# A change to a kernel

A Trainium2 kernel in raw Bass. Each change is traced through the code before it is run; then its result is given, and at the end why.

## The inputs

The reference program's inputs, by name, type and shape:

~~~text
L0_attn_x: float32 [4, 512, 256]
L0_attn_wq: float32 [256, 256]
L0_attn_bq: float32 [256]
L0_attn_wk: float32 [256, 256]
L0_attn_bk: float32 [256]
L0_attn_wv: float32 [256, 256]
L0_attn_bv: float32 [256]
L0_attn_wg: float32 [256, 256]
L0_attn_bg: float32 [256]
L0_attn_wo: float32 [256, 256]
L0_attn_bo: float32 [256]
L0_attn_gn_w: float32 [256]
L0_attn_gn_b: float32 [256]
L0_attn_gamma: float32 [16]
L0_ffn_gate_kernel: float32 [256, 8]
L0_ffn_w0_kernel: float32 [8, 256, 512]
L0_ffn_w1_kernel: float32 [8, 256, 512]
L0_ffn_wo_kernel: float32 [8, 512, 256]
L0_c: float32 [4, 256]
L0_wmod: float32 [256, 1536]
~~~

## The kernel

This version passes the check below. Parts that the changes do not touch are left out, as marked.

~~~python
from contextlib import ExitStack
import concourse.bass as bass
from concourse import mybir
F32 = mybir.dt.float32
I32 = mybir.dt.int32
U32 = mybir.dt.uint32
ALU = mybir.AluOpType
ACT = mybir.ActivationFunctionType
AX = mybir.AxisListType
P = 128
B, S, D = 4, 512, 256
H, DH = 16, 16
FT = D // P
HPT = H // FT
NC = S // P
NTOK = B * S
E, F = 8, 512
KF = F // P
TOPK = 2
EPS = 1e-5
COMB, TOK, BAT, ROW = D, D + E, D + E + 1, D + E + 2
META = ROW - D
# ... lines 23 to 28 stand in the diff
TAIL = [("st0", "dve"), ("h2T0", "act"), ("h2T1", "act"), ("logits", "dve"), ("st1", "dve"), ("rank", "dve"),
        ("st2", "dve"), ("gn", "dve"), ("wo01", "dve"), ("wo23", "dve")]
LATER = ("h2T0", "h2T1", "logits", "rank")
CREDIT = 2
class Ring:
    def __init__(self, items, banks, full, drained, later=()):
        self.names = [n for n, _ in items]
        self.who = [w for _, w in items]
        self.banks, self.full, self.drained, self.later = banks, full, drained, later
    def round(self, b, name):
        return b + 1 if name in self.later else b
    def bank(self, name):
        return self.banks[self.names.index(name) % 2]
    def filled(self, b, name):
        return self.round(b, name) * len(self.names) + (self.names.index(name) + 1)
    def drains(self, b, name):
        return self.count(self.round(b, name), self.names.index(name))
# ... lines 46 to 54 left out
def adaln_block(nc, x, wq, bq, wk, bk, wv, bv, wg, bg, wo, bo, gn_w, gn_b, gamma,
                gate_k, w0, w1, wo_e, c, wmod, out):
    ctx = ExitStack()
    with ctx:
        def sb(name, shape, dt=F32):
            return ctx.enter_context(nc.sbuf_tensor(name, shape, dt))
# ... lines 61 to 63 left out
        routed = nc.dram_tensor("routed", [PAD_ROW + P, ROW], F32, kind="Internal").ap()
        gb_dram = nc.dram_tensor("gb_dram", [B, D], F32, kind="Internal").ap()
        gsc_dram = nc.dram_tensor("gsc_dram", [B, 3 * D], F32, kind="Internal").ap()
        xs = sb("xs", [P, B * NC, D])
        wq_s, wk_s, wv_s, wg_s, wo_s = (sb(n, [P, FT, D]) for n in ("wq_s", "wk_s", "wv_s", "wg_s", "wo_s"))
# ... lines 69 to 76 left out
        ident, tri, ones, blk, blkavg = (sb(n, [P, P]) for n in ("ident", "tri", "ones", "blk", "blkavg"))
# ... lines 78 to 80 left out
        ebase_i, ebase = sb("ebase_i", [P, E], I32), sb("ebase", [P, E])
        tokid = sb("tokid", [P, B * NC], I32)
        batid = sb("batid", [P, B * NC], I32)
        tmpl = sb("tmpl", [P, ROW])
        saT, ca1T = sb("saT", [P, FT, B]), sb("ca1T", [P, FT, B])
        gsc = sb("gsc", [P, B, 3 * D])
        dmask = sb("dmask", [P, H, P])
# ... lines 88 to 92 left out
        hT = sb("hT", [P, FT, S])
# ... lines 94 to 98 left out
        sm = sb("sm", [P, 4, 4 * P])
# ... lines 100 to 107 left out
        h2 = sb("h2", [P, NC, ROW])
        h2T = hT
# ... lines 110 to 118 left out
        carry = sb("carry", [P, NC + 1, E])
        pos, posk, posf = sb("pos", [P, NC, E]), sb("posk", [P, 2, NC, E]), sb("posf", [P, 2, NC])
        idx = sb("idx", [P, 2, NC], I32)
        cnt, cnti, tls, stc, enc, bas = (sb("cnt", [E, 1]), sb("cnti", [E, 1], I32), sb("tls", [E, 1]),
# ... lines 123 to 143 stand in the diff
        def sems(names):
            return [sem(n) for n in names.split()]
        c_in, wmod_in, small_in, w_in, wo_in, we_in, gsc_in = sems("c_in wmod_in small_in w_in wo_in we_in gsc_in")
        x_in = sems("x_in0 x_in1 x_in2 x_in3")
        const_zero, const_ready, tmpl_ready, dve_const = sems("const_zero const_ready tmpl_ready dve_const")
        setup_chain, ln1_chain, front_chain, tail_chain, table_chain = sems(
            "setup_chain ln1_chain front_chain tail_chain table_chain")
        tanh_c, silu_ready, setup_pe, modT_ready, modrow_ready, bgh_ready, setup_done = sems(
            "tanh_c silu_ready setup_pe modT_ready modrow_ready bgh_ready setup_done")
        gb_out, gsc_out, tmpl_out = sems("gb_out gsc_out tmpl_out")
        var1, rstd1, xn_ready, qd_ready, qx_pool, qx_act, z_ready = sems(
            "var1 rstd1 xn_ready qd_ready qx_pool qx_act z_ready")
# ... lines 156 to 166 stand in the diff
        added, added_ok, pool_passed, dve_passed = sems("added added_ok pool_passed dve_passed")
        SMALL, CONSTS = 16 * 10, 12
        N_FRONT_CHAIN, N_TAIL_CHAIN = 4, 45
        def row_loads(i, s):
            if isinstance(i, int):
                return i // 2 + 1
            return loop_loads[0] + s // 2 + 1
# ... lines 174 to 190 stand in the diff
        x_v = x.rearrange("b (t p) d -> b p t d", p=P)
        out_v = out[0:NTOK, :].rearrange("(b t p) d -> b p t d", p=P, t=NC)
        wk_v = lambda w: w.rearrange("(k p) n -> p k n", p=P)
        col = lambda v: v.rearrange("(k p) -> p k", p=P)
# ... lines 195 to 200 stand in the diff
            for s, v in pairs:
                eng.wait_ge(s, v)
            eng.sem_inc(passed, 1)
# ... lines 204 to 209 left out
        def _(sp):
# ... lines 211 to 233 left out
            sp.wait_ge(tmpl_ready, 1)
            sp.dma_start(routed[PAD_ROW:PAD_ROW + P, :], tmpl[:, :]).then_inc(tmpl_out, 16)
            sp.wait_ge(setup_pe, 3)
# ... lines 237 to 263 stand in the diff
        @block.gpsimd
        def _(pool):
            g = nc.gpsimd
            for t, value in ((ident[:, :], 0.0), (tri[:, :], 1.0), (blk[:, :], 1.0), (hmask[:, :], 1.0),
                             (tmpl[:, :], 0.0)):
                last = g.memset(t, value)
            last.then_inc(const_zero, 1)
# ... lines 271 to 302 left out
            def group_power(b):
                wait(pool, tail.drains(b, "gn"))
                power(grs[:, :], gve[:, :], FT, grstd)
            def modulate(b):
                pool.wait_ge(var2, b + 1)
                power(rs2[:, :], ve2[:, :], NC, rstd2)
                hv = h2[:, :, 0:D]
                pool.wait_ge(h2n_ready, NC * b + NC)
                g.tensor_tensor(hv, hv, gsc[:, bass.ds(b, 1), 2 * D:3 * D].broadcast_to([P, NC, D]),
                                ALU.mult).then_inc(h2m_ready, 1)
                pool.wait_ge(h2m_ready, b + 1)
                g.tensor_tensor(hv, hv, gsc[:, bass.ds(b, 1), D:2 * D].broadcast_to([P, NC, D]),
                                ALU.add).then_inc(h2_ready, 1)
            def scatter(b, tiles):
                if 0 in tiles:
                    settle(pool, [(idx_ready, b + 1), (row_ready, b + 1)], pool_passed)
                for t in tiles:
                    for k in range(TOPK):
                        g.indirect_dma_start(routed, bass.IndirectOffsetOnAxis(ap=idx[:, k, t:t + 1], axis=0),
                                             h2[:, t, :], None).then_inc(scattered, 16)
            def scatter_done(b):
                pool.wait_ge(scattered, 16 * (TOPK * NC) * b + 16 * (TOPK * NC))
                pool.sem_inc(h2_free, 1)
# ... lines 326 to 336 left out
            with pool.Fori(0, B - 1) as b:
# ... lines 338 to 341 left out
                expand_q(b + 1, 2)
                scatter(b, (0,))
# ... lines 344 to 360 stand in the diff
                settle(pool, [(y_done, i + 3)], pool_passed)
                g.indirect_dma_start(out, bass.IndirectOffsetOnAxis(
                    ap=meta[s % 4][:, TOK - D:TOK - D + 1].bitcast(I32), axis=0), ey[s % 2], None,
# ... lines 364 to 376 stand in the diff
            a = nc.scalar
            act.wait_ge(c_in, 16)
            a.activation(c_t, c_s, ACT.Tanh, scale=0.5).then_inc(tanh_c, 1)
# ... lines 380 to 406 left out
            def expand_q(b, c):
# ... lines 408 to 410 left out
                for h in range(HPT):
                    a.activation(qx[:, 1, h * P:(h + 1) * P], qT[:, 1, c * P:(c + 1) * P], ACT.Copy,
                                 scale=hmask[:, h:h + 1]).then_inc(qx_act, 1)
            def group_normed(b):
                act.wait_ge(gn_ab, b + 1)
                for ft in range(FT):
                    a.activation(ro[:, ft, :], ret[ft][:, :], ACT.Identity, scale=gA[:, ft:ft + 1],
                                 bias=gB[:, ft:ft + 1]).then_inc(ro_ready, 1)
# ... lines 419 to 425 stand in the diff
            act.sem_inc(tail.drained["act"], CREDIT + 2)
            act.sem_inc(front.drained["act"], CREDIT)
            act.sem_inc(ro_ready, 2)
# ... lines 429 to 438 left out
            with act.Fori(0, B - 1) as b:
# ... lines 440 to 448 left out
                h2_features(b)
                top_tanh(b)
# ... lines 451 to 459 stand in the diff
                act.wait_ge(dn_full, i + 1)
                a.copy(eit[s % 2], ps[5][:, :].rearrange("p (k n) -> p k n", k=KF)).then_inc(it_act, 1)
# ... lines 462 to 474 stand in the diff
            class Chain:
                def __init__(self, s, per):
# ... lines 477 to 479 left out
                def inc(self, ins):
                    ins.then_inc(self.s, 1)
                    self.k += 1
                def value(self):
                    return self.s, self.b * self.per + self.k
                def wait(self):
                    dve.wait_ge(*self.value())
                def link(self, ins):
                    self.inc(ins)
                    self.wait()
# ... lines 490 to 577 left out
            def gates_and_rows(b):
# ... lines 579 to 584 left out
                for n, t0 in (("v01", 0), ("v23", 2)):
                    dve.wait_ge(front.full, front.filled(b, n))
                    for t in range(2):
                        ins = v.tensor_tensor(heads(vx[:, t0 + t, :], H // 2),
# ... lines 589 to 601 left out
            def chunk_dve(b, c, between=None):
                if c < NC - 1:
# ... lines 604 to 611 left out
                    if c:
# ... lines 613 to 615 left out
                        for ft in range(FT):
                            v.scalar_tensor_tensor(out=state[:, ft, :], in0=state[:, ft, :],
                                                   scalar=qdec[:, ft, P:P + 1], in1=stt[:, ft, :],
                                                   op0=ALU.mult, op1=ALU.add).then_inc(state_up, 1)
                for g in range(4):
# ... lines 621 to 623 left out
                    v.tensor_tensor(sm[:, g, :], sc[n % 2][:, :],
                                    dmask[:, 4 * g:4 * g + 4, :].rearrange("p h n -> p (h n)"),
                                    ALU.mult).then_inc(masked, 1)
                    if g == 1 and between is not None:
                        between()
            def group_norm(b):
                tl.start(b)
                settle(dve, [(pv_done, grp(b, 4 * NC) + 4)], dve_passed)
                for ft in range(FT):
                    tl.inc(v.bn_stats(gst[:, ft, :], ret[ft][:, :]))
                settle(dve, [tl.value()], dve_passed)
                tl.inc(v.bn_aggr(gmv[:, 0, :], gst[:, 0, :]))
# ... lines 636 to 638 left out
                tl.link(v.tensor_copy(gav[:, :, :], gb_[:, 0:2 * FT].rearrange("p (k m) -> p k m", k=FT)))
                tl.link(v.tensor_tensor(gd[:, :], gmv[:, :, 0], gav[:, :, 0], ALU.subtract))
                v.tensor_tensor(gd2[:, :], gd[:, :], gd[:, :], ALU.mult).then_inc(gn_dev, 1)
                dve.wait_ge(tail.full, tail.filled(b, "gn"))
                v.scalar_tensor_tensor(out=gve[:, :], in0=gb_[:, 8:8 + FT], scalar=EPS, in1=gav[:, :, 1],
                                       op0=ALU.add, op1=ALU.add).then_inc(tail.drained["dve"], 1)
                dve.wait_ge(grstd, b + 1)
                tl.link(v.scalar_tensor_tensor(out=gA[:, :], in0=grs[:, :], scalar=0.5, in1=gnw_s[:, :],
# ... lines 647 to 658 stand in the diff
                    tl.link(v.tensor_tensor(att, att, bo_bc[:, :].unsqueeze(1).broadcast_to([P, 2, D]), ALU.add))
                    tl.link(v.tensor_tensor(att, att, gsc[:, bass.ds(b, 1), 0:D].broadcast_to([P, 2, D]), ALU.mult))
                    xv = xs[:, bass.ds(NC * b + t0, 2), :]
                    v.tensor_tensor(xv, xv, att, ALU.add).then_inc(tail.drained["dve"], 1)
                settle(dve, [tail.drains(b, "wo23")], dve_passed)
                norm_stats(tl, NC * b, NC, 0, st2, mv2, ve2, var2)
            def second_norm(b):
                dve.wait_ge(rstd2, b + 1)
                dve.wait_ge(h2_free, b + 1)
                for t in range(NC):
                    v.tensor_scalar(h2[:, t, 0:D], tile_of_x(NC * b + t), mv2[:, t, 0:1], rs2[:, t:t + 1],
                                    ALU.subtract, ALU.mult).then_inc(h2n_ready, 1)
            def choose(b):
                dve.wait_ge(tail.full, tail.filled(b, "logits"))
                v.tensor_copy(lg[:, :, :], tail.bank("logits")[:, 0:NC * E].rearrange("p (t e) -> p t e", e=E))\
# ... lines 674 to 723 left out
            dve.sem_inc(tail.drained["dve"], 1)
            dve.wait_ge(rstd1, 2)
            dve.wait_ge(gsc_in, 16)
            with dve.Fori(0, B - 1) as b:
                chunk_dve(b, 2)
# ... lines 729 to 734 stand in the diff
                chunk_dve(b + 1, 0)
# ... lines 736 to 779 stand in the diff
                dve.wait_ge(added_ok, i + 1)
# ... lines 781 to 799 stand in the diff
                const = isinstance(i, int)
                if not (const and not 0 <= i - 1 < N_TILES):
                    hidden(i - 1, s - 1)
                if not (const and not 0 <= i - 2 < N_TILES):
                    weighted(i - 2, s - 2)
                if not (const and not 0 <= i + 1 < N_TILES):
# ... lines 806 to 813 stand in the diff
            pe.wait_ge(silu_ready, 1)
            pe.wait_ge(const_ready, CONSTS)
            for k in range(FT):
                last = tr(ps[4][:, k * B:(k + 1) * B], c_t[:, k * P:(k + 1) * P], ident[0:B, 0:B])
            last.then_inc(setup_pe, 1)
            pe.wait_ge(silu_ready, 2)
            pe.wait_ge(wmod_in, 16)
            for m in range(2 * FT):
                for k in range(FT):
                    last = mm(ps[5][:, m * B:(m + 1) * B], wmod_s[:, k, m * P:(m + 1) * P], siluT[:, k, :],
# ... lines 824 to 850 left out
            def rows_v_k(b):
                for n, t0 in (("v01", 0), ("v23", 2)):
                    wait(pe, front.free(b, n))
                    for t in range(2):
                        for k in range(FT):
                            last = mm(front.bank(n)[:, t * D:(t + 1) * D], hT[:, k, (t0 + t) * P:(t0 + t + 1) * P],
                                      wv_s[:, k, :], start=k == 0, stop=k == FT - 1)
                    last.then_inc(front.full, 1)
                wait(pe, front.drains(b, "k1"))
                for n, c0, m in (("kd01", 0, 2), ("kd2", 2, 1)):
                    wait(pe, front.free(b, n))
                    for c in range(m):
                        for ft in range(FT):
                            last = tr(front.bank(n)[:, c * D + ft * P:c * D + (ft + 1) * P],
                                      kT[:, ft, (c0 + c) * P:(c0 + c + 1) * P], ident[:, :])
                    last.then_inc(front.full, 1)
            def chunk_pe(b, c):
                cs = slice(c * P, (c + 1) * P)
                if c == 0:
                    pe.wait_ge(ro_ready, 2 * b + 2)
                    pe.wait_ge(qd_ready, 2 * b + 2)
                    wait(pe, front.drains(b, "kd2"))
                else:
                    if c == 1:
                        wait(pe, tail.drains(b, "st0"))
                        if isinstance(b, int) and b == 0:
                            pe.sem_inc(tail.full, 3)
# ... lines 878 to 882 left out
                if c < NC - 1:
                    n = f"st{c}"
                    wait(pe, tail.free(b, n))
                    for ft in range(FT):
                        last = mm(tail.bank(n)[:, ft * P:(ft + 1) * P], kd[:, c, ft * P:(ft + 1) * P],
                                  heads(vx[:, c, ft * D:(ft + 1) * D], HPT // 2), start=True, stop=True)
                    last.then_inc(tail.full, 1)
                for g in range(4):
# ... lines 891 to 893 left out
                    elif g == 2:
                        pe.wait_ge(qx_act, NC * HPT * b + HPT * (c + 1))
                    pe.wait_ge(masked, grp(b, n) + 1)
                    mm(sc[n % 2][:, :], kT[:, ft, cs], qx[:, ft, (g % 2) * 512:(g % 2 + 1) * 512],
                       start=True, stop=True).then_inc(scored, 1)
                for g in range(4):
                    n, ft = 4 * c + g, g // 2
                    pe.wait_ge(masked, grp(b, n) + (1 + 2))
                    for i in range(4):
                        j, q = (4 * (g % 2) + i) // 2, i % 2
                        at = ft * D + j * 4 * DH + q * 2 * DH
                        last = mm(ret[ft][32 * j:32 * j + 32, cs], vx[:, c, at:at + 2 * DH],
                                  sm[:, g, i * P:(i + 1) * P], start=c == 0 and q == 0, stop=q == 1,
                                  skip_group_check=True)
                    last.then_inc(pv_done, 1)
            def average(b):
                pe.wait_ge(gn_stat, b + 1)
                wait(pe, tail.free(b, "gn"))
                mm(tail.bank("gn")[:, 0:2 * FT], blkavg[:, :], gmv[:, :, :].rearrange("p k m -> p (k m)"),
                   start=True, stop=True).then_inc(gn_full, 1)
            def average_dev(b):
                pe.wait_ge(gn_dev, b + 1)
                mm(tail.bank("gn")[:, 8:8 + FT], blkavg[:, :], gd2[:, :], start=True, stop=True)\
                    .then_inc(tail.full, 1)
            def out_rows(b):
                pe.wait_ge(prod_ready, 2 * b + 2)
                for n, t0 in (("wo01", 0), ("wo23", 2)):
                    wait(pe, tail.free(b, n))
                    for t in range(2):
                        for k in range(FT):
# ... lines 924 to 937 stand in the diff
                    for k in range(FT):
                        last = mm(tail.bank("logits")[:, t * E:(t + 1) * E], h2T[:, k, t * P:(t + 1) * P],
                                  gate_s[:, k, :], start=k == 0, stop=k == FT - 1)
                last.then_inc(tail.full, 1)
            def rank(b):
                wait(pe, tail.free(b, "rank"))
                pe.wait_ge(msk_ready, b + 1)
                mv = msk[:, :, :].rearrange("p t e -> p (t e)")
                mm(tail.bank("rank")[:, 0:NC * E], tri[:, :], mv, start=True, stop=True)
                mm(tail.bank("rank")[:, 64:64 + NC * E], ones[:, :], mv, start=True, stop=True).then_inc(tail.full, 1)
# ... lines 948 to 959 left out
            with pe.Fori(0, B - 1) as b:
# ... lines 961 to 964 left out
                wait(pe, front.drains(b + 1, "hT1"))
# ... lines 966 to 968 left out
                out_rows(b)
                project(b + 1, "k", wk_s, [1])
# ... lines 971 to 1007 stand in the diff
                    last = tr(ps[4][:, k * P:(k + 1) * P], rows[s % 2][:, k * P:(k + 1) * P], ident[:, :])
# ... lines 1009 to 1015 stand in the diff
                pe.wait_ge(in_done, 2 * i + 6)
                pe.wait_ge(it_act, i + 1)
                for k in range(KF):
# ... lines 1019 to 1050 stand in the diff
def kernel(**inputs):
    import numpy as _np
# ... lines 1053 to 1065 left out
~~~

## The check

Each version is built for the chip and then run in the instruction-level simulator with its race detector on. The run must end, and the outputs must be finite and agree with the reference within bounds. A version can fail by a data race, a semaphore race, a deadlock, NaN or inf, wrong values, a read of memory that it has not written, or a refusal by the build. The simulator fills memory that was never written with NaN and refuses most reads of bytes that still belong to an earlier tile.

## Change 1, to the kernel above

~~~diff
--- before.py
+++ after.py
@@ -23,6 +23,8 @@
 REGION = NTOK + P
 PAD_ROW = E * REGION
 N_TILES = (NTOK * TOPK + E * (P - 1)) // P
+EARLY = 10
+assert EARLY <= ((B - 1) * S * TOPK - E * (P - 1)) // P
 WE = FT * F * 2 + KF * D
 FRONT = [("hT0", "act"), ("hT1", "act"), ("q0", "act"), ("q1", "act"), ("k0", "act"), ("k1", "act"),
          ("g0", "act"), ("g1", "act"), ("v01", "dve"), ("v23", "dve"), ("kd01", "dve"), ("kd2", "dve")]
@@ -123,21 +125,25 @@
                                          sb("stc", [E, 1]), sb("enc", [E, 1]), sb("bas", [E, 1]))
         ecol_i, ecol, tile_i, tile_f = (sb("ecol_i", [E, 1], I32), sb("ecol", [E, 1]),
                                         sb("tile_i", [E, N_TILES], I32), sb("tile_f", [E, N_TILES]))
-        ge, ine, row0 = (z[0:E, 0, 64 * u:64 * u + N_TILES] for u in range(3))
-        tab = z[0:E, 1, 0:2 * N_TILES].rearrange("e (a n) -> e a n", a=2)
-        tabi = sb("tabi", [1, 2, N_TILES], I32)
+        ge, ine, row0 = (hT[0:E, 0, 64 * u:64 * u + N_TILES] for u in range(3))
+        tab = hT[0:E, 1, 0:2 * N_TILES].rearrange("e (a n) -> e a n", a=2)
+        tabi = [sb(f"tabi{u}", [1, 2, N_TILES], I32) for u in range(2)]
+        base0, tlf, done = sb("base0", [E, 1]), sb("tlf", [E, 1]), sb("done", [E, 1])
         padr, padi = sb("padr", [1, E]), sb("padi", [1, E], I32)
-        rows = [h2[:, 0, :], h2[:, 1, :]]
+        rows = [w[:, :, :].rearrange("p k n -> p (k n)")[:, 0:ROW] for w in (wq_s, wk_s)]
         rT = [xn[:, 2 * u, :].rearrange("p (k n) -> p k n", k=FT) for u in range(2)]
         eth = [sm[:, u, :] for u in range(2)]
-        ein = [sm[:, 2 + u, :] for u in range(2)]
+        ein = [dmask[:, 4 * u:4 * u + 4, :].rearrange("p h n -> p (h n)") for u in range(2)]
         eit = [qx[:, u, 0:F].rearrange("p (k n) -> p k n", k=KF) for u in range(2)]
-        ey = [hT[:, u, 0:D] for u in range(2)]
-        gbr = [hT[:, u, D:2 * D] for u in range(2)]
+        ey = [wg_s[:, u, :] for u in range(2)]
+        gbr = [wv_s[:, u, :] for u in range(2)]
         meta = [sb(f"meta{u}", [P, META]) for u in range(4)]
         ps = [ctx.enter_context(nc.psum_tensor(f"ps{i}", [P, 512], F32)) for i in range(8)]
         ret = [ps[0], ps[1]]
         sc = [ps[2], ps[3]]
+        up_ps = [[ps[2], ps[3]], [ps[0], ps[1]]]
+        down_ps = [ps[6][:, 0:D], ps[6][:, D:2 * D]]
+        table_ps = ps[4][:, D:2 * D]
         front = Ring(FRONT, [ps[4], ps[5]], sem("front_full"), {"act": sem("front_act"), "dve": sem("front_dve")})
         tail = Ring(TAIL, [ps[6], ps[7]], sem("tail_full"), {"act": sem("tail_act"), "dve": sem("tail_dve")},
                     LATER)
@@ -156,11 +162,12 @@
         scored, masked, pv_done, state_up = sems("scored masked pv_done state_up")
         gn_stat, gn_full, gn_dev, grstd, gn_ab, ro_ready, prod_ready = sems(
             "gn_stat gn_full gn_dev grstd gn_ab ro_ready prod_ready")
-        x2_out, var2, rstd2, h2n_ready, h2m_ready, h2_ready, row_ready = sems(
-            "x2_out var2 rstd2 h2n_ready h2m_ready h2_ready row_ready")
+        x2_out, x2_last, var2, rstd2, h2n_ready, h2m_ready, h2_ready, row_ready = sems(
+            "x2_out x2_last var2 rstd2 h2n_ready h2m_ready h2_ready row_ready")
         vd_ready, vt_ready, msk_ready, idx_ready, scattered, h2_free = sems(
             "vd_ready vt_ready msk_ready idx_ready scattered h2_free")
-        pad_ready, pad_out, tls_ready, table_pe, tab_ready = sems("pad_ready pad_out tls_ready table_pe tab_ready")
+        pad_ready, pad_early, pad_out, tls_ready, table_pe, tab_ready = sems(
+            "pad_ready pad_early pad_out tls_ready table_pe tab_ready")
         row_in, gbr_in = sems("row_in0 row_in1"), sems("gbr_in0 gbr_in1")
         rt_full, rt_dve, row_used, up0_full, up1_full, th_done, in_done, it_full, it_act, dn_full, y_done = sems(
             "rt_full rt_dve row_used up0_full up1_full th_done in_done it_full it_act dn_full y_done")
@@ -174,17 +181,20 @@
         def gbr_value(i, s):
             return gbr_in[s % 2], 16 * row_loads(i, s)
         loop_loads = [None]
-        def run_steps(eng, step):
-            lead = 2
-            loops = (N_TILES - 1 - lead) // 4
-            for i in range(lead):
+        def run_steps(eng, step, first=0):
+            loops = (N_TILES - 1 - EARLY) // 4
+            for i in range(first, EARLY):
                 step(i, i)
+            if eng is not nc.scalar:
+                eng.wait_ge(tab_ready, 4)
             with eng.Fori(0, loops) as j:
                 loop_loads[0] = 2 * j
-                for s in range(lead, lead + 4):
+                for s in range(EARLY, EARLY + 4):
                     step(4 * j + s, s)
-            for i in range(lead + 4 * loops, N_TILES + 2):
+            for i in range(EARLY + 4 * loops, N_TILES + 2):
                 step(i, i)
+        def table(i):
+            return tabi[0] if isinstance(i, int) and i < EARLY else tabi[1]
         def heads(ap, pairs):
             base = [list(d) for d in ap.ap]
             return bass.AP(ap.tensor, ap.offset, [base[0], [4 * DH, pairs], [3 * DH, 2], [1, DH]])
@@ -195,6 +205,8 @@
         wmod_v = wk_v(wmod)
         we_v = [(0, w0, FT, F), (FT * F, w1, FT, F), (2 * FT * F, wo_e, KF, D)]
         w0e = lambda e, k: we[:, e, k * F:(k + 1) * F]
+        def h2T_bank(b, ft):
+            return ps[7] if isinstance(b, int) and b == B - 1 else tail.bank(f"h2T{ft}")
         def wait(eng, pair):
             eng.wait_ge(pair[0], pair[1])
         def settle(eng, pairs, passed):
@@ -237,27 +249,38 @@
             sp.wait_ge(gb_out, 16)
             load_expert(E - 2)
             load_expert(E - 1)
-            with sp.Fori(0, B) as b:
+            def store_x(b, done_sem):
                 wait(sp, tail.drains(b, "wo23"))
                 sp.dma_start(out_v[bass.ds(b, 1)].rearrange("b p t d -> p (b t) d"),
-                             xs[:, bass.ds(b * NC, NC), :]).then_inc(x2_out, 16)
-            sp.wait_ge(pad_ready, 1)
-            for e in range(E):
-                r = sp.value_load(padi[0:1, e:e + 1], min_val=0, max_val=PAD_ROW - P)
-                sp.dma_start(routed[bass.ds(r, P), :], tmpl[:, :]).then_inc(pad_out, 16)
+                             xs[:, bass.ds(b * NC, NC), :]).then_inc(done_sem, 16)
+            with sp.Fori(0, B - 1) as b:
+                store_x(b, x2_out)
+            def load_rows(i, s):
+                r = sp.value_load(table(i)[0:1, 0, bass.ds(i, 1)], min_val=0, max_val=PAD_ROW)
+                sp.wait_ge(row_used, i + 1)
+                sp.dma_start(rows[s % 2], routed[bass.ds(r, P), :]).then_inc(row_in[s % 2], 16)
             sp.wait_ge(tab_ready, 2)
+            sp.wait_ge(h2_free, B)
+            for i in range(EARLY):
+                load_rows(i, i)
+                if i == 2:
+                    store_x(B - 1, x2_last)
+                if i == 7:
+                    sp.wait_ge(pad_ready, 1)
+                    for e in range(E):
+                        r = sp.value_load(padi[0:1, e:e + 1], min_val=0, max_val=PAD_ROW - P)
+                        sp.dma_start(routed[bass.ds(r, P), :], tmpl[:, :]).then_inc(pad_out, 16)
+            sp.wait_ge(tab_ready, 4)
             sp.wait_ge(tmpl_out, 16)
             sp.wait_ge(pad_out, 16 * E)
             sp.wait_ge(scattered, 16 * TOPK * NC * B)
-            def load_rows(i, s, n):
-                r = sp.value_load(tabi[0:1, 0, bass.ds(i, 1)], min_val=0, max_val=PAD_ROW)
-                sp.wait_ge(row_used, i + 1)
-                sp.dma_start(rows[s % 2], routed[bass.ds(r, P), :]).then_inc(row_in[s % 2], 16)
-            with sp.Fori(0, N_TILES // 4) as j:
-                for s in range(4):
-                    load_rows(4 * j + s, s, 2 * j + s // 2)
-            for i in range(N_TILES // 4 * 4, N_TILES):
-                load_rows(i, i, i // 2)
+            loads = (N_TILES - EARLY) // 4
+            with sp.Fori(0, loads) as j:
+                for s in range(EARLY, EARLY + 4):
+                    load_rows(4 * j + s, s)
+            for i in range(EARLY + 4 * loads, N_TILES):
+                load_rows(i, i)
+            sp.wait_ge(x2_last, 16)
             sp.wait_ge(x2_out, 16 * B)
             sp.wait_ge(gb_out, 16)
             sp.wait_ge(added, 16 * N_TILES)
@@ -344,17 +367,13 @@
                 expand_q(b + 1, 3)
                 scatter(b, (1, 2, 3))
                 scatter_done(b)
-            group_power(B - 1)
-            modulate(B - 1)
-            scatter(B - 1, range(NC))
-            scatter_done(B - 1)
-            def fetch_gb(i, s, n):
+            def fetch_gb(i, s):
                 settle(pool, [(row_used, i + 3), (y_done, i + 1)], pool_passed)
                 g.indirect_dma_start(gbr[s % 2], None, gb_dram, bass.IndirectOffsetOnAxis(
                     ap=meta[s % 4][:, BAT - D:BAT - D + 1].bitcast(I32), axis=0)).then_inc(gbr_in[s % 2], 16)
             def add_rows(i, s, first=False, last=False):
                 if not last:
-                    fetch_gb(i + 1, s + 1, None)
+                    fetch_gb(i + 1, s + 1)
                 if not first:
                     pool.wait_ge(added, 16 * i)
                     pool.sem_inc(added_ok, 1)
@@ -364,13 +383,22 @@
                     compute_op=ALU.add).then_inc(added, 16)
             pool.sem_inc(added_ok, 4)
             pool.wait_ge(gb_out, 16)
-            pool.wait_ge(x2_out, 16 * B)
-            fetch_gb(0, 0, None)
-            add_rows(0, 0, first=True)
-            with pool.Fori(0, (N_TILES - 3) // 4) as j:
-                for s in range(1, 5):
+            pool.wait_ge(x2_out, 16 * (B - 1))
+            group_power(B - 1)
+            fetch_gb(0, 0)
+            modulate(B - 1)
+            for i in range(EARLY):
+                add_rows(i, i, first=i == 0)
+                if i == 2:
+                    scatter(B - 1, (0, 1))
+                if i == 3:
+                    scatter(B - 1, (2, 3))
+            pool.wait_ge(x2_last, 16)
+            loops = (N_TILES - 1 - EARLY) // 4
+            with pool.Fori(0, loops) as j:
+                for s in range(EARLY, EARLY + 4):
                     add_rows(4 * j + s, s)
-            for i in range(N_TILES - 2, N_TILES):
+            for i in range(EARLY + 4 * loops, N_TILES):
                 add_rows(i, i, last=i == N_TILES - 1)
         @block.scalar
         def _(act):
@@ -419,7 +447,7 @@
             def h2_features(b):
                 for ft in range(FT):
                     act.wait_ge(tail.full, tail.filled(b, f"h2T{ft}"))
-                    a.copy(h2T[:, ft, :], tail.bank(f"h2T{ft}")[:, :]).then_inc(tail.drained["act"], 1)
+                    a.copy(h2T[:, ft, :], h2T_bank(b, ft)[:, :]).then_inc(tail.drained["act"], 1)
             def top_tanh(b):
                 act.wait_ge(vd_ready, b + 1)
                 a.activation(vt[:, :], vd[:, :], ACT.Tanh, scale=0.5).then_inc(vt_ready, 1)
@@ -451,9 +479,6 @@
             b = B - 1
             expand_q(b, 2)
             expand_q(b, 3)
-            group_normed(b)
-            h2_features(b)
-            top_tanh(b)
             act.sem_inc(it_act, 1)
             def turn_back(i, s):
                 act.wait_ge(it_full, i + 3)
@@ -462,13 +487,20 @@
             def tanh_part(i, s):
                 act.wait_ge(up0_full, i + 1)
                 act.wait_ge(in_done, 2 * i + 2)
-                a.activation(eth[s % 2], ps[2 * (s % 2)][:, :], ACT.Tanh, scale=0.5).then_inc(th_done, 1)
+                a.activation(eth[s % 2], up_ps[s % 2][0][:, :], ACT.Tanh, scale=0.5).then_inc(th_done, 1)
             def act_step(i, s):
                 if not (isinstance(i, int) and not 0 <= i - 1 < N_TILES):
                     turn_back(i - 1, s - 1)
                 if not (isinstance(i, int) and i >= N_TILES):
                     tanh_part(i, s)
-            run_steps(act, act_step)
+            group_normed(b)
+            for i in range(4):
+                act_step(i, i)
+                if i == 2:
+                    h2_features(b)
+                if i == 3:
+                    top_tanh(b)
+            run_steps(act, act_step, first=4)
         @block.vector
         def _(dve):
             v = nc.vector
@@ -647,12 +679,13 @@
                                                op0=ALU.mult, op1=ALU.mult))
                 tl.link(v.tensor_tensor(gt[:, :], gav[:, :, 0], gA[:, :], ALU.mult))
                 v.tensor_tensor(gB[:, :], gnb_s[:, :], gt[:, :], ALU.subtract).then_inc(gn_ab, 1)
-            def attention_out(b):
+            def gated(b):
                 for ft in range(FT):
                     dve.wait_ge(ro_ready, 2 * b + (2 + ft + 1))
                     v.tensor_tensor(ro[:, ft, :], ro[:, ft, :],
                                     z[:, ft, :],
                                     ALU.mult).then_inc(prod_ready, 1)
+            def attention_out(b):
                 for n, t0 in (("wo01", 0), ("wo23", 2)):
                     dve.wait_ge(tail.full, tail.filled(b, n))
                     att = tail.bank(n)[:, :].rearrange("p (t d) -> p t d", t=2)
@@ -729,6 +762,7 @@
                 chunk_dve(b, 3, between=lambda: normed(b + 1))
                 group_norm(b)
                 decay_q(b + 1)
+                gated(b)
                 attention_out(b)
                 gates_and_rows(b + 1)
                 second_norm(b)
@@ -736,44 +770,47 @@
                 choose(b)
                 chunk_dve(b + 1, 1)
                 places(b)
-            b = B - 1
-            chunk_dve(b, 2)
-            chunk_dve(b, 3)
-            group_norm(b)
-            attention_out(b)
-            dve.sem_inc(tail.drained["dve"], 1)
-            second_norm(b)
-            choose(b)
-            dve.sem_inc(tail.drained["dve"], 1)
-            places(b)
             tb.start(0)
-            tb.link(v.tensor_tensor(padr[:, :], carry[0:1, 0, :], ebase[0:1, :], ALU.add))
-            v.tensor_copy(padi[:, :], padr[:, :]).then_inc(pad_ready, 1)
-            tb.link(v.tensor_scalar(bas[:, :], ecol[:, :], float(REGION), float(-PAD_ROW), ALU.mult, ALU.add))
-            dve.wait_ge(table_pe, 1)
-            tb.link(v.tensor_scalar(cnti[:, :], ps[2][0:E, 0:1], float(P - 1), None, ALU.add))
-            tb.link(v.tensor_scalar(cnti[:, :], cnti[:, :], 7, None, ALU.logical_shift_right))
-            v.tensor_copy(tls[:, :], cnti[:, :]).then_inc(tls_ready, 1)
-            dve.wait_ge(table_pe, 2)
-            dve.wait_ge(tls_ready, 1)
-            tb.inc(v.tensor_copy(stc[:, :], ps[3][0:E, 0:1]))
-            tb.link(v.tensor_tensor(enc[:, :], ps[3][0:E, 0:1], tls[:, :], ALU.add))
-            tb.inc(v.tensor_scalar(ge, tile_f[:, :], stc[:, 0:1], None, ALU.is_ge))
-            tb.link(v.scalar_tensor_tensor(out=bas[:, :], in0=stc[:, :], scalar=float(-P), in1=bas[:, :],
-                                           op0=ALU.mult, op1=ALU.add))
-            tb.inc(v.scalar_tensor_tensor(out=ine, in0=tile_f[:, :], scalar=enc[:, 0:1], in1=ge,
-                                          op0=ALU.is_lt, op1=ALU.mult))
-            tb.link(v.tensor_scalar(row0, tile_f[:, :], float(P), bas[:, 0:1], ALU.mult, ALU.add))
-            tb.inc(v.tensor_tensor(tab[:, 0, :], row0, ine, ALU.mult))
-            v.tensor_scalar(tab[:, 1, :], ine, ecol[:, 0:1], None, ALU.mult).then_inc(tls_ready, 1)
-            dve.wait_ge(table_pe, 3)
-            v.tensor_scalar(tabi[:, 0, :], ps[3][0:1, 128:128 + N_TILES], float(PAD_ROW), None,
-                            ALU.add).then_inc(tab_ready, 1)
-            v.tensor_copy(tabi[:, 1, :], ps[3][0:1, 128 + N_TILES:128 + 2 * N_TILES]).then_inc(tab_ready, 1)
-            dve.wait_ge(tab_ready, 2)
-            dve.sem_inc(row_used, 2)
-            dve.sem_inc(in_done, 4)
-            dve.sem_inc(y_done, 2)
+            def tiles_of_experts(rnd):
+                if rnd:
+                    tb.link(v.tensor_tensor(padr[:, :], carry[0:1, 0, :], ebase[0:1, :], ALU.add))
+                    v.tensor_copy(padi[:, :], padr[:, :]).then_inc(pad_ready, 1)
+                else:
+                    tb.link(v.memset(done[:, :], 0.0))
+                    v.tensor_scalar(base0[:, :], ecol[:, :], float(REGION), float(-PAD_ROW), ALU.mult, ALU.add)\
+                        .then_inc(pad_early, 1)
+            def tiles_before(rnd):
+                dve.wait_ge(table_pe, 3 * rnd + 1)
+                tb.link(v.tensor_scalar(cnti[:, :], table_ps[0:E, 0:1], float(P - 1) * rnd, None, ALU.add))
+                tb.link(v.tensor_scalar(cnti[:, :], cnti[:, :], 7, None, ALU.logical_shift_right))
+                tb.link(v.tensor_copy(tlf[:, :], cnti[:, :]))
+                v.tensor_tensor(tls[:, :], tlf[:, :], done[:, :], ALU.subtract).then_inc(tls_ready, 1)
+            def tile_columns(rnd):
+                dve.wait_ge(table_pe, 3 * rnd + 2)
+                dve.wait_ge(tls_ready, 2 * rnd + 1)
+                tb.link(v.tensor_scalar(stc[:, :], table_ps[0:E, 1:2], float(EARLY * rnd), None, ALU.add))
+                tb.inc(v.tensor_tensor(enc[:, :], stc[:, :], tls[:, :], ALU.add))
+                tb.link(v.scalar_tensor_tensor(out=bas[:, :], in0=stc[:, :], scalar=float(-P), in1=base0[:, :],
+                                               op0=ALU.mult, op1=ALU.add))
+                tb.inc(v.tensor_scalar(ge, tile_f[:, :], stc[:, 0:1], None, ALU.is_ge))
+                tb.link(v.scalar_tensor_tensor(out=bas[:, :], in0=done[:, :], scalar=float(P), in1=bas[:, :],
+                                               op0=ALU.mult, op1=ALU.add))
+                tb.inc(v.scalar_tensor_tensor(out=ine, in0=tile_f[:, :], scalar=enc[:, 0:1], in1=ge,
+                                              op0=ALU.is_lt, op1=ALU.mult))
+                tb.link(v.tensor_scalar(row0, tile_f[:, :], float(P), bas[:, 0:1], ALU.mult, ALU.add))
+                if not rnd:
+                    tb.link(v.tensor_scalar(done[:, :], stc[:, :], -1.0, float(EARLY), ALU.mult, ALU.add))
+                    tb.link(v.scalar_tensor_tensor(out=done[:, :], in0=done[:, :], scalar=0.0, in1=tls[:, :],
+                                                   op0=ALU.max, op1=ALU.min))
+                tb.link(v.tensor_tensor(tab[:, 0, :], row0, ine, ALU.mult))
+                v.tensor_scalar(tab[:, 1, :], ine, ecol[:, 0:1], None, ALU.mult).then_inc(tls_ready, 1)
+            def table_rows(rnd):
+                dve.wait_ge(table_pe, 3 * rnd + 3)
+                v.tensor_scalar(tabi[rnd][:, 0, :], table_ps[0:1, 128:128 + N_TILES], float(PAD_ROW), None,
+                                ALU.add).then_inc(tab_ready, 1)
+                v.tensor_copy(tabi[rnd][:, 1, :], table_ps[0:1, 128 + N_TILES:128 + 2 * N_TILES])\
+                    .then_inc(tab_ready, 1)
+                dve.wait_ge(tab_ready, 2 * rnd + 2)
             def take_rows(i, s):
                 dve.wait_ge(rt_full, i + 1)
                 v.tensor_copy(rT[s % 2], ps[4][:, 0:D].rearrange("p (k n) -> p k n", k=FT)).then_inc(rt_dve, 1)
@@ -781,19 +818,19 @@
                 v.tensor_copy(meta[s % 4][:, :].bitcast(I32), rows[s % 2][:, D:ROW].bitcast(I32)).then_inc(row_used, 1)
             def silu_mul(i, s):
                 dve.wait_ge(th_done, i + 1)
-                v.scalar_tensor_tensor(out=eth[s % 2], in0=eth[s % 2], scalar=1.0, in1=ps[2 * (s % 2)][:, :],
+                v.scalar_tensor_tensor(out=eth[s % 2], in0=eth[s % 2], scalar=1.0, in1=up_ps[s % 2][0][:, :],
                                        op0=ALU.add, op1=ALU.mult).then_inc(in_done, 1)
             def hidden(i, s):
                 dve.wait_ge(up1_full, i + 1)
                 dve.wait_ge(in_done, 2 * i + 5)
                 dve.wait_ge(it_full, i + 1)
-                v.tensor_tensor(ein[s % 2], eth[s % 2], ps[2 * (s % 2) + 1][:, :], ALU.mult).then_inc(in_done, 1)
+                v.tensor_tensor(ein[s % 2], eth[s % 2], up_ps[s % 2][1][:, :], ALU.mult).then_inc(in_done, 1)
             def weighted(i, s):
-                e = dve.value_load(tabi[0:1, 1, bass.ds(i, 1)], min_val=0, max_val=E - 1)
+                e = dve.value_load(table(i)[0:1, 1, bass.ds(i, 1)], min_val=0, max_val=E - 1)
                 dve.wait_ge(dn_full, i + 3)
                 wait(dve, gbr_value(i, s))
                 dve.wait_ge(added_ok, i + 3)
-                v.scalar_tensor_tensor(out=ey[s % 2], in0=ps[6 + s % 2][:, 0:D],
+                v.scalar_tensor_tensor(out=ey[s % 2], in0=down_ps[s % 2],
                                        scalar=meta[s % 4][:, bass.ds(e, 1)], in1=gbr[s % 2],
                                        op0=ALU.mult, op1=ALU.mult).then_inc(y_done, 1)
             def dve_step(i, s):
@@ -806,8 +843,42 @@
                     take_rows(i + 1, s + 1)
                 if not (const and not 0 <= i < N_TILES):
                     silu_mul(i, s)
+            b = B - 1
+            tiles_of_experts(0)
+            tiles_before(0)
+            tile_columns(0)
+            table_rows(0)
+            dve.sem_inc(row_used, 2)
+            dve.sem_inc(in_done, 4)
+            dve.sem_inc(y_done, 2)
+            chunk_dve(b, 2)
+            chunk_dve(b, 3)
             take_rows(0, 0)
-            run_steps(dve, dve_step)
+            group_norm(b)
+            take_rows(1, 1)
+            gated(b)
+            silu_mul(0, 0)
+            hidden(0, 0)
+            attention_out(b)
+            dve.sem_inc(tail.drained["dve"], 1)
+            take_rows(2, 2)
+            silu_mul(1, 1)
+            second_norm(b)
+            for i in range(2, 8):
+                dve_step(i, i)
+                if i == 3:
+                    choose(b)
+                    dve.sem_inc(tail.drained["dve"], 1)
+                elif i == 4:
+                    places(b)
+                    tiles_of_experts(1)
+                elif i == 5:
+                    tiles_before(1)
+                elif i == 6:
+                    tile_columns(1)
+                elif i == 7:
+                    table_rows(1)
+            run_steps(dve, dve_step, first=8)
         @block.tensor
         def _(pe):
             mm, tr = nc.tensor.matmul, nc.tensor.transpose
@@ -924,14 +995,17 @@
                             last = mm(tail.bank(n)[:, t * D:(t + 1) * D], ro[:, k, (t0 + t) * P:(t0 + t + 1) * P],
                                       wo_s[:, k, :], start=k == 0, stop=k == FT - 1)
                     last.then_inc(tail.full, 1)
-            def router(b):
+            def turn_h2(b):
                 pe.wait_ge(h2_ready, b + 1)
                 for ft in range(FT):
                     n = f"h2T{ft}"
                     wait(pe, tail.free(b, n))
+                    if isinstance(b, int) and b == B - 1 and ft:
+                        wait(pe, tail.drains(b, "h2T0"))
                     for t in range(NC):
-                        last = tr(tail.bank(n)[:, t * P:(t + 1) * P], h2[:, t, ft * P:(ft + 1) * P], ident[:, :])
+                        last = tr(h2T_bank(b, ft)[:, t * P:(t + 1) * P], h2[:, t, ft * P:(ft + 1) * P], ident[:, :])
                     last.then_inc(tail.full, 1)
+            def router(b):
                 wait(pe, tail.free(b, "logits"))
                 wait(pe, tail.drains(b, "h2T1"))
                 for t in range(NC):
@@ -971,37 +1045,27 @@
                 project(b + 1, "g", wg_s)
                 rows_v_k(b + 1)
                 chunk_pe(b + 1, 0)
+                turn_h2(b)
                 router(b)
                 chunk_pe(b + 1, 1)
                 rank(b)
-            b = B - 1
-            chunk_pe(b, 2)
-            chunk_pe(b, 3)
-            average(b)
-            average_dev(b)
-            out_rows(b)
-            wait(pe, tail.drains(b, "wo23"))
-            pe.sem_inc(tail.full, 1)
-            router(b)
-            wait(pe, tail.drains(b, "logits"))
-            pe.sem_inc(tail.full, 1)
-            rank(b)
-            pe.wait_ge(pad_ready, 1)
-            mm(ps[2][0:E, 0:1], carry[:, 0, :], ident[:, 0:1], start=True, stop=True).then_inc(table_pe, 1)
-            pe.wait_ge(tls_ready, 1)
-            mm(ps[3][0:E, 0:1], tri[0:E, 0:E], tls[:, :], start=True, stop=True).then_inc(table_pe, 1)
-            pe.wait_ge(tls_ready, 2)
-            mm(ps[3][0:1, 128:128 + 2 * N_TILES], ones[0:E, 0:1], tab[:, :, :].rearrange("e a n -> e (a n)"),
-               start=True, stop=True).then_inc(table_pe, 1)
-            pe.wait_ge(tab_ready, 2)
-            wait(pe, tail.drains(B - 1, "rank"))
-            pe.wait_ge(we_in, 16 * 3 * E)
-            pe.sem_inc(it_full, 2)
-            pe.sem_inc(dn_full, 2)
+            def counts(rnd):
+                if rnd:
+                    pe.wait_ge(pad_ready, 1)
+                else:
+                    pe.wait_ge(pad_early, 1)
+                mm(table_ps[0:E, 0:1], carry[:, 0, :], ident[:, 0:1], start=True, stop=True).then_inc(table_pe, 1)
+            def firsts(rnd):
+                pe.wait_ge(tls_ready, 2 * rnd + 1)
+                mm(table_ps[0:E, 1:2], tri[0:E, 0:E], tls[:, :], start=True, stop=True).then_inc(table_pe, 1)
+            def fold(rnd):
+                pe.wait_ge(tls_ready, 2 * rnd + 2)
+                mm(table_ps[0:1, 128:128 + 2 * N_TILES], ones[0:E, 0:1], tab[:, :, :].rearrange("e a n -> e (a n)"),
+                   start=True, stop=True).then_inc(table_pe, 1)
             def weights(e, o, n):
                 return we[:, bass.ds(e, 1), o:o + n].rearrange("p a n -> p (a n)")
-            def turn_rows(i, s, n):
-                pe.wait_ge(row_in[s % 2], 16 * n)
+            def turn_rows(i, s):
+                pe.wait_ge(row_in[s % 2], 16 * row_loads(i, s))
                 if not (isinstance(i, int) and i < 1):
                     pe.wait_ge(rt_dve, i)
                 for k in range(FT):
@@ -1009,7 +1073,7 @@
                 last.then_inc(rt_full, 1)
             def up(i, s, e, which, done):
                 for k in range(FT):
-                    last = mm(ps[2 * (s % 2) + which][:, :], rT[s % 2][:, k, :],
+                    last = mm(up_ps[s % 2][which][:, :], rT[s % 2][:, k, :],
                               weights(e, (which * FT + k) * F, F), start=k == 0, stop=k == FT - 1)
                 last.then_inc(done, 1)
             def turn_hidden(i, s):
@@ -1019,32 +1083,61 @@
                     last = tr(ps[5][:, k * P:(k + 1) * P], ein[s % 2][:, k * P:(k + 1) * P], ident[:, :])
                 last.then_inc(it_full, 1)
             def down(i, s):
-                e = pe.value_load(tabi[0:1, 1, bass.ds(i, 1)], min_val=0, max_val=E - 1)
+                e = pe.value_load(table(i)[0:1, 1, bass.ds(i, 1)], min_val=0, max_val=E - 1)
                 pe.wait_ge(it_act, i + 2)
                 pe.wait_ge(y_done, i + 1)
                 for k in range(KF):
-                    last = mm(ps[6 + s % 2][:, 0:D], eit[s % 2][:, k, :], weights(e, 2 * FT * F + k * D, D),
+                    last = mm(down_ps[s % 2], eit[s % 2][:, k, :], weights(e, 2 * FT * F + k * D, D),
                               start=k == 0, stop=k == KF - 1)
                 last.then_inc(dn_full, 1)
-            def pe_step(i, s):
+            def pe_step(i, s, between=None):
                 const = isinstance(i, int)
                 here = not (const and i >= N_TILES)
                 before = not (const and not 0 <= i - 1 < N_TILES)
                 if here:
-                    e = pe.value_load(tabi[0:1, 1, bass.ds(i, 1)], min_val=0, max_val=E - 1)
+                    e = pe.value_load(table(i)[0:1, 1, bass.ds(i, 1)], min_val=0, max_val=E - 1)
                     pe.wait_ge(rt_dve, i + 1)
                     pe.wait_ge(in_done, 2 * i + 2)
                     up(i, s, e, 0, up0_full)
+                if between is not None:
+                    between()
                 if before:
                     turn_hidden(i - 1, s - 1)
                 if not (const and i + 1 >= N_TILES):
-                    turn_rows(i + 1, s + 1, row_loads(i + 1, s + 1))
+                    turn_rows(i + 1, s + 1)
                 if here:
                     up(i, s, e, 1, up1_full)
                 if before:
                     down(i - 1, s - 1)
-            turn_rows(0, 0, 1)
-            run_steps(pe, pe_step)
+            b = B - 1
+            counts(0)
+            firsts(0)
+            fold(0)
+            chunk_pe(b, 2)
+            chunk_pe(b, 3)
+            pe.wait_ge(tab_ready, 2)
+            pe.wait_ge(we_in, 16 * 3 * E)
+            pe.sem_inc(it_full, 2)
+            pe.sem_inc(dn_full, 2)
+            turn_rows(0, 0)
+            average(b)
+            pe_step(0, 0, between=lambda: average_dev(b))
+            out_rows(b)
+            wait(pe, tail.drains(b, "wo23"))
+            pe.sem_inc(tail.full, 1)
+            pe_step(1, 1)
+            pe_step(2, 2)
+            turn_h2(b)
+            pe_step(3, 3, between=lambda: router(b))
+            def last_rank():
+                wait(pe, tail.drains(b, "logits"))
+                pe.sem_inc(tail.full, 1)
+                rank(b)
+            pe_step(4, 4, between=last_rank)
+            pe_step(5, 5, between=lambda: counts(1))
+            pe_step(6, 6, between=lambda: firsts(1))
+            pe_step(7, 7, between=lambda: fold(1))
+            run_steps(pe, pe_step, first=8)
 _INS = ["attn_x", "attn_wq", "attn_bq", "attn_wk", "attn_bk", "attn_wv", "attn_bv", "attn_wg", "attn_bg", "attn_wo",
         "attn_bo", "attn_gn_w", "attn_gn_b", "attn_gamma", "ffn_gate_kernel", "ffn_w0_kernel", "ffn_w1_kernel",
         "ffn_wo_kernel", "c", "wmod"]
~~~

### Trace

1. The hunks in order.
- Constants: `EARLY = 10`, with an assert.
- Buffers: tables move from `z` to `hT[0:E]`, `tabi` becomes two tensors, and `base0`, `tlf`, `done` are new. `rows` move to `wq_s`/`wk_s`, `ein` to `dmask`, `ey`/`gbr` to `wg_s`/`wv_s`. `up_ps` is banks 2,3 and 0,1; `down_ps` is two halves of `ps[6]`; `table_ps` is the upper half of `ps[4]`.
- Semaphores: `x2_last` and `pad_early` are added.
- `run_steps` starts its loop at EARLY; `table(i)` picks a table; `h2T_bank` uses `ps[7]` for the last batch.
- SP: `store_x` runs B-1 times on `x2_out` and once on `x2_last`; early row loads and pad stores are interleaved.
- Pool: early `add_rows` run beside the last batch's modulate and scatter.
- ACT: the last batch is interleaved with steps 0 to 3.
- DVE: `gated` is split off, the table is built in two rounds, and steps 0 to 7 are interleaved.
- PE: `turn_h2` is split off, and `counts`/`firsts`/`fold` run in two rounds with `between` hooks.

2. Assert and trip counts. N_TILES = (4096 + 1016)//128 = 39. The bound is (3072 - 1016)//128 = 16, so 10 passes. `run_steps` has loops = 28//4 = 7, covering i = 10..37, and the tail covers 38, 39, 40. SP has loads = 29//4 = 7, then i = 38. Pool has 10..37, then 38 with `last`. In `row_loads`, j=0, s=10 gives 0+5+1 = 6 = 10//2+1, and j=6, s=13 gives 12+6+1 = 19 = 37//2+1. The counts agree.

3. First early loads. SP waits `tab_ready` 2 and `h2_free` B = 4. `second_norm(0)` waits `h2_free` 1, so one seed exists in left-out lines, and `scatter_done(0..2)` brings 4. `load_rows(0)` waits `row_used` 1, and DVE seeds 2 after `table_rows(0)`. Are wq_s and wk_s still being read? `tab_ready` 2 needs `table_pe` 3, issued by PE after the loop that holds the last projections. TensorE matmuls complete in program order according to the Trainium skill's TensorE page, so this closes.

4. Can the interleaving deadlock?
- Pool's `fetch_gb(0)` needs `row_used` 3 (seed 2 plus `take_rows(0)`, ahead of `group_norm`) and `y_done` 1 (seed 2).
- PE step 0 runs `average_dev` after `up`, then `turn_rows(1)` needing `rt_dve` 1, which is met. DVE's `take_rows(1)` follows `group_norm`.
- DVE `silu_mul(0)` and `hidden(0)` precede `attention_out`; PE finishes step 0 before `out_rows`, whose `prod_ready` comes from the earlier `gated(b)`.
- PE step 2 needs `rt_dve` 3 and `in_done` 6: take_rows(2), and 4+2.
- `hidden(1)` runs in DVE step 2, after `second_norm`, which waits for Pool's `rstd2`; Pool needs `row_used` 3 before it.

5. Steps 3 to 7. PE step 3 does router before `turn_rows(4)`; ACT's `h2_features` follows its step 2, and `choose` follows DVE step 3. PE step 4 does rank, fed by `choose`; `choose` also waits for `top_tanh` after ACT step 3. `places` follows DVE step 4. Pool stops at `scatter` after `add_rows(2)`. Does DVE step 4 need more from Pool? `weighted(2)` needs gbr 2 (fetched in `add_rows(1)`) and `added_ok` 5 (seed 4, plus one from `add_rows(1)`). It does not. SP's `store_x(B-1)` at i=2 waits only for wo23, and `pad_ready` at i=7 comes after DVE step 4, which needs row 5. The early part moves.

6. `table_ps` in bank 4. In round 1, `turn_rows(6)` writes bank 4; `take_rows(6)` in DVE step 5 waits for it before `tiles_before(1)` reads. PE's next write there is `firsts(1)`, behind `tls_ready` 3, the last increment of `tiles_before(1)`. `fold(1)` waits `tls_ready` 4, and `tile_columns(1)` reads `table_ps` before that. Ordered.

7. Table in `hT`. Round 0 writes after `table_pe` 2, behind router(2) on PE; ACT overwrites `hT` with h2T only after `turn_h2(3)`, behind `fold(0)`. Round 1 writes after `table_pe` 5, which is `firsts(1)`, behind router(3). This closes. `dmask` is overwritten by DVE itself after `chunk_dve(b, 3)`.

8. `down_ps` puts both parities in `ps[6]`. `down(i)` waits `y_done` i+1, which with the seed of 2 orders only `weighted(i-2)` before it. `weighted(i-1)` reads the other half of the same bank. Does another wait order them? `turn_hidden(i)` waits `hidden(i)`, which DVE issues just before `weighted(i-1)`; `turn_rows(i+2)` needs only `take_rows(i+1)`, from the previous DVE step. Nothing orders that pair. The Trainium skill's PSUM page says two engines in one bank and quadrant at once collide even on disjoint columns. The collision needs `weighted(i-1)` to be held by `gbr` or `added_ok` past two transposes groups and an `up`, so it is possible rather than certain.

9. `table(i)` in the first loop trip. At j=0, s=10, `down(i - 1)` and `weighted(i - 2)` receive expressions worth 9 and 8, so `isinstance(i, int)` is false and `tabi[1]` is read. Does `tabi[1]` hold tiles 8 and 9? Round 1 sets `stc` to `table_ps` plus 10, so `ge` is 0 for tiles below 10, `ine` is 0 and the expert entry is 0. Tile 8 or 9 really belongs to expert 0 only if expert 0 alone fills 9 or 10 tiles of the first 1536 tokens. `up(9)` used `tabi[0]` but `down(9)` uses expert 0; `weighted(8)` at s=10 and `weighted(9)` at s=11 take meta column 0. The values are finite and wrong for ordinary routing.

10. The end of SP. The stores are now `with sp.Fori(0, B - 1) as b: store_x(b, x2_out)`. The loop end is exclusive, since PE's `Fori(0, B - 1)` is followed by `b = B - 1`. `x2_out` thus gets 3·16 = 48. The fourth store is `store_x(B - 1, x2_last)`. Pool's wait was changed to `16 * (B - 1)`. SP's closing lines are `sp.wait_ge(x2_last, 16)` and then the unchanged `sp.wait_ge(x2_out, 16 * B)`, which asks for 64. No other printed line increments `x2_out`, and the old loop of B stores supplied exactly 64. SP stays at 48 of 64 for ever, on every schedule.

11. Weighing. Step 10 is certain: the run cannot end, so the wrong values of step 9 never reach a comparison. Step 8 could be reported earlier as a bank conflict, but only if timing makes it overlap. The forecast is a hang on SP's last `x2_out` wait, with the bank-6 overlap second and the wrong expert for tiles 8 and 9 third.

Verdict before the run: it deadlocks (chance of passing: 2 in 100).

### Result

The version failed with a data race.

~~~text
PsumBankConflict: PSUM bank conflict (core 0): PE WRITE(ps6) and the earlier DVE READ(ps6) both use PSUM bank 6, partitions 0-31, and nothing orders them: the earlier instruction is DVE instruction #482 and engine PE is only synchronized with DVE instructions through #481.
Prior Instruction I-2052 : DVE TensorScalarPtr out=[dt.float32@wg_s_set:[[512, 128], [1, 256]]] in=[dt.float32@ps6_set:[[512, 128], [1, 256]], dt.float32@meta0_set:R[DVE_tmp_2055][[10, 128], [1, 1]], dt.float32@wv_s_set:[[512, 128], [1, 256]]] op0=AluOpType.mult reverse0=False op1=AluOpType.mult reverse1=False apply_transpose=False is_tensor_scalar_addr=False is_scalar_tensor_tensor=True is_tensor_tensor_scan=False negate_second_output=False  update:S[y_done]++1
Current Instruction I-3390 :  PE Matmult out=[dt.float32@ps6_set+256:[[512, 128], [1, 256]]] in=[dt.float32@we_set:R[PE_tmp_3388][[24576, 128], [1, 256]], dt.float32@qx_set+1024:[[2048, 128], [1, 128]]] start_tensor_calc=True stop_tensor_calc=False tile_size=(128, 128) tile_position=(0, 0) 
~~~

## Trying a fix

Step 8 found it: DVE #482, reading `ps6` with `meta0`, fits `weighted(0)`; PE's write at `ps6`+256 fits `down(1)`, synchronized only through #481. `down` must wait for `y_done` at `i + 2`. Steps 9 and 10 are mended too: early experts in `tabi[1]`, 48 on `x2_out`.

~~~diff
--- before.py
+++ after.py
@@ -282,5 +282,5 @@
                 load_rows(i, i)
             sp.wait_ge(x2_last, 16)
-            sp.wait_ge(x2_out, 16 * B)
+            sp.wait_ge(x2_out, 16 * (B - 1))
             sp.wait_ge(gb_out, 16)
             sp.wait_ge(added, 16 * N_TILES)
@@ -809,5 +809,8 @@
                 v.tensor_scalar(tabi[rnd][:, 0, :], table_ps[0:1, 128:128 + N_TILES], float(PAD_ROW), None,
                                 ALU.add).then_inc(tab_ready, 1)
-                v.tensor_copy(tabi[rnd][:, 1, :], table_ps[0:1, 128 + N_TILES:128 + 2 * N_TILES])\
+                new = EARLY * rnd
+                if rnd:
+                    tb.link(v.tensor_copy(tabi[1][:, 1, 0:EARLY], tabi[0][:, 1, 0:EARLY]))
+                v.tensor_copy(tabi[rnd][:, 1, new:N_TILES], table_ps[0:1, 128 + N_TILES + new:128 + 2 * N_TILES])\
                     .then_inc(tab_ready, 1)
                 dve.wait_ge(tab_ready, 2 * rnd + 2)
@@ -1086,5 +1089,5 @@
                 e = pe.value_load(table(i)[0:1, 1, bass.ds(i, 1)], min_val=0, max_val=E - 1)
                 pe.wait_ge(it_act, i + 2)
-                pe.wait_ge(y_done, i + 1)
+                pe.wait_ge(y_done, i + 2)
                 for k in range(KF):
                     last = mm(down_ps[s % 2], eit[s % 2][:, k, :], weights(e, 2 * FT * F + k * D, D),
~~~

With the seed of 2, `y_done` at `i + 2` means `weighted(i - 1)` has finished. That needs only `down(i - 1)` and Pool work already reachable, so no cycle appears; `down(0)` passes on the seed. Tiles 8 and 9 keep their experts, and SP ends at 48. The remaining risk is a later conflict the early stop hid, such as early DMAs on `routed` or `out` beside the last batch's. Chance of passing: 66 in 100.

The patched version passed the check.

The pass confirms the three hunks together; none was tried alone, and the patched version was not run on a chip. The `y_done` wait cures the fault with just the order that one bank needs. It gives up overlap of `down(i)` with `weighted(i - 1)`. The forecast's "needs only" is too narrow: on DVE `hidden(i)` comes first too, and the last batch's work between the early steps.

## Why change 1 failed

The Trainium skill's PSUM page gives the deciding rule: a bank and quadrant is the unit, so disjoint columns do not help. The kernel before the change used `ps[6 + s % 2]`: neighbouring tiles were in different banks, and `i + 1` was enough. A chip can be harmed: that page says overlap is not arbitrated, raises `PSUM_COLLISION` and corrupts reads. Whether this pair overlaps in time was not run.

The trace in hindsight. Step 8 found the pair and the missing order. Its "possible rather than certain" holds for an overlap in time on a chip, but step 11 carried it over to the check and ranked the pair below the hang, to be reported "only if timing makes it overlap". That treated the check as a test of simultaneous access. The message objects because "nothing orders them", and the waits leave that order out on every schedule. The access comes in the early steps and SP's last wait at the end, so the race was met first.

Step 10's arithmetic stands: `x2_out` gets 48 from the printed stores while SP asks for 64. The patched version asks for `16 * (B - 1)`. Step 9 stands as well: `table(i)` gives `tabi[1]` for tiles 8 and 9 in the first loop trip, and the patched version copies `tabi[0][:, 1, 0:EARLY]` into it. The failing run reached neither fault, so neither effect was seen.

To carry over. When a double buffer moves from two PSUM banks to two column halves of one bank, check that the waits order each PE write against the other half's reader too. For this check, rank such an unordered pair by where it stands in the program, not by whether the accesses would overlap in time.
